# A change to a kernel

A Trainium2 kernel in raw Bass. Each change is traced through the code before it is run; then its result is given, and at the end why.

## The inputs

From the reference program:

~~~python
kernel_name = 'mk_conv_preact_d4_conv_nhwc128_7b5b6c'
~~~

The reference program's inputs, by name, type and shape:

~~~text
x: float32 [2, 32, 128, 128]
L0_conv_wK: float32 [2, 1, 32, 16, 16, 2]
L0_conv_wKs: float32 [32, 1]
L0_conv_bKs: float32 [32]
L0_conv_wQ: float32 [2, 1, 32, 16, 16, 2]
L0_conv_wQs: float32 [32, 1]
L0_conv_bQs: float32 [32]
L0_conv_wV: float32 [2, 1, 32, 16, 16, 2]
L0_conv_wVs: float32 [32, 1]
L0_conv_bVs: float32 [32]
L0_conv_wP: float32 [2, 32, 1, 32, 32, 2]
L0_conv_wPs: float32 [1, 32]
L0_conv_bPs: float32 [1]
L0_conv_wM0: float32 [2, 1, 1, 32, 32, 2]
L0_conv_wM0s: float32 [1, 1]
L0_conv_bM0s: float32 [1]
L0_conv_wM1: float32 [2, 1, 1, 32, 32, 2]
L0_conv_wM1s: float32 [1, 1]
L0_conv_bM1s: float32 [1]
L0_conv_norm_g: float32 [6]
L0_conv_norm_b: float32 [6]
L1_conv_norm1_w: float32 [1]
L1_conv_norm1_b: float32 [1]
L1_conv_Kcw: float32 [1, 32, 32, 17, 2]
L1_conv_Ksw: float32 [32, 1]
L1_conv_Qcw: float32 [1, 32, 32, 17, 2]
L1_conv_Qsw: float32 [32, 1]
L1_conv_Vcw: float32 [1, 32, 32, 17, 2]
L1_conv_Vsw: float32 [32, 1]
L1_conv_Pcw: float32 [32, 1, 64, 33, 2]
L1_conv_Psw: float32 [1, 32]
L1_conv_attn_w: float32 [1]
L1_conv_attn_b: float32 [1]
L1_conv_norm2_w: float32 [1]
L1_conv_norm2_b: float32 [1]
L1_conv_m0cw: float32 [1, 1, 64, 33, 2]
L1_conv_m0sw: float32 [1, 1]
L1_conv_m1cw: float32 [1, 1, 64, 33, 2]
L1_conv_m1sw: float32 [1, 1]
L1_conv_mon_w: float32 [1]
L1_conv_mon_b: float32 [1]
L2_conv_bias: float32 [1, 32, 1, 1]
L2_conv_up_filter: float32 [1, 1, 12, 12]
L2_conv_dn_filter: float32 [1, 1, 12, 12]
L3_conv_weight_real: float32 [32, 32, 128, 65]
L3_conv_weight_imag: float32 [32, 32, 128, 65]
~~~

## The kernel

This version passes the check below. Parts that the changes do not touch are left out, as marked.

~~~python
import numpy as np
import concourse.bass as bass
from concourse import mybir
from contextlib import ExitStack
NIMG, B, T, H, W = 64, 2, 32, 128, 128
NH = 32
KY, KX, KC = 64, 33, 17
KQ = -(-KX // 4)
EPS = 1e-5
SLOPE, GAIN = 0.2, float(np.sqrt(2.0))
TAPS = 12
P_G, P_B, P_M0S, P_M1S, P_BM0, P_BM1, P_BP = 0, 6, 12, 13, 14, 15, 16
P_BQ, P_BK, P_QS, P_KS, P_PS, P_BV, P_VS, P_Q00, P_K00, P_P00 = range(32, 352, 32)
PROW = 352
C_FA, C_FB1, C_FB2, C_XB1, C_XB2 = 0, 128, 194, 260, 359
C_X21, C_X22, C_E, C_D, C_ID, C_ONE = 458, 558, 658, 786, 914, 1042
C_SR, C_SI, C_MASK = 1170, 1298, 1426
NCONST = 1428
K_FA, K_FB, K_E, K_DC, K_DS, K_ID, K_ROW, K_FLIP = 0, 256, 451, 963, 1091, 1219, 1347, 1351
NCONST3 = 1479
def shape_constants():
    pix = np.arange(128)
# ... lines 23 to 32 left out
    for n, at in ((0, C_XB1), (1, C_XB2)):
        t[:, at:at + 99] = np.c_[re[n], im[n] - re[n], re[n] + im[n]]
    for n, at in ((0, C_X21), (1, C_X22)):
# ... lines 36 to 44 left out
    for at, sign in ((C_SR, 1), (C_SI, -1)):
# ... lines 46 to 67 left out
def build(nc, io):
    f32, bf16 = mybir.dt.float32, mybir.dt.bfloat16
    ALU, ACT, AX = mybir.AluOpType, mybir.ActivationFunctionType, mybir.AxisListType
    mult, add, sub, amax = ALU.mult, ALU.add, ALU.subtract, ALU.max
    NL = 2
    NLINE = 52
    ctx = ExitStack()
    with ctx:
        SB = 53200
        sb = ctx.enter_context(nc.sbuf_tensor("sb", [128, SB], f32))
        bank = [ctx.enter_context(nc.psum_tensor(f"bank{i}", [128, 512], f32)) for i in range(8)]
        scratch_xn = nc.dram_tensor("scratch_xn", [NIMG, H, W], f32)
        scratch_ln = nc.dram_tensor("scratch_ln", [NLINE * 256], f32)
        scratch_x = nc.dram_tensor("scratch_x", [NIMG, H, W], f32)
        scratch_xb = nc.dram_tensor("scratch_xb", [NIMG, 3, KX, KY], f32)
        def sem(name):
            return ctx.enter_context(nc.semaphore(name))
        def at(off, dims, lo=0, hi=128, of=sb):
            pitch = SB if of is sb else 512
            return bass.AP(tensor=of, offset=off + lo * pitch, ap=[[pitch, hi - lo]] + [list(d) for d in dims])
        def pat(bk, off, dims, lo=0, hi=128):
            return at(off, dims, lo, hi, bank[bk])
        XR, XA, FF, CST = 0, 8192, 16384, 24576
        SEL = CST + NCONST
        SM = SEL + 512
        PR = SM
        ST = PR + 2 * PROW
        MS, DV, SQ, QQ, VS = ST + 384, ST + 448, ST + 576, ST + 704, ST + 832
        S0, C0, S1, C1, S2, C2 = (ST + 896 + 64 * i for i in range(6))
        S3, C3, S5, C5 = (S2 + 128 + 16 * i for i in range(4))
        RW = C5 + 16
        R_GO, R_CT, R_SS, R_Q0, R_K0, R_TMP = (RW + 32 * i for i in range(6))
        D0 = RW + 192
        EPSC = D0 + 1
        VP = D0 + 2
        WM = VP + 4
        WI = WM + 2 * 2 * 66
        U = WI + 2 * 66
        AF, BP = U, U + 1632
        AT = AF
        MB, MT = BP + 3168, BP + 3232
        V0 = MT + 64
        assert V0 + 17728 <= SB, V0
        NQ = KQ * KY
        PW, VW, VF = V0, V0 + 2 * NQ, V0 + 4 * NQ
        BF = VF + 128
        PARTS = [BF + 3 * NQ + i * (3 * NQ // 2) for i in range(3)]
        QK, QKF, QT = V0 + 12864, V0 + 15040, V0 + 15168
        assert QT + 1088 + 64 <= V0 + 17728 and PARTS[2] + 3 * NQ // 2 <= QK
        GG, XB, X2 = V0, V0 + 8192, V0 + 14528
        TX, TG, ZZ = V0, V0 + 3264, V0 + 8192
        SC, TP = ZZ + 512, ZZ + 1536
        XT = V0
        XC, BX, SY, ZC = V0, V0 + 1536, V0 + 4608, V0 + 8832
        YR = ZC + 1024
        assert YR + KX * 192 <= SB
        HH = U
        GR, SP, T1, T2, ZM = HH + 8192, HH + 10496, HH + 11024, HH + 11552, HH + 12080
        NP_ = W + 6
        XP, MAT, YY = XA, XA + NIMG * NP_, U
        LN = XA
        BI, TP2, CS = WM, LN + NLINE * 256, LN + NLINE * 256 + 288
        Y_N, Y_B, Y_A = NP_, 4 * NP_, 8 * NP_
        G3 = SEL
        XM = (2 * 8320, G3 + 3 * 4096)
        CK = XM[1] + 64 * 130
        XQ = CK + NCONST3
        TT = XQ + 2 * 2080
        WB = (0, 8320)
        YM, YT = G3, 0
        Z3, XO, OO = G3 + 8320, G3, G3 + 2048
        assert TT + 640 <= SB and Z3 + 2048 <= XM[1] and XM[0] + 8320 <= G3
        def cst(col, n, lo=0, hi=128):
            return sb[lo:hi, CST + col:CST + col + n]
        def par(L, col, lo=0, hi=128):
            return sb[lo:hi, PR + L * PROW + col:PR + L * PROW + col + 1]
        names = """x_loaded consts_loaded weights_loaded sel_cast
            stat_sums mean_ready var_in var_ready std_ready dve_order pool_order act_order
            gn_ready xn_ready a_form b_form hi_ready r1_ready mid_ready r2_ready lo_ready parts_moved a_psum
            g_psum g_ready x2_psum x2_ready xb_psum xb_ready sym_psum xb_stored xn_stored
            zero_t t_ready z_ready z_used gout_psum exp_in exp_ready
            mix_ready mixT_psum mixT_ready attn_ready attnT_psum attnT_ready xt_loaded
            skip_psum skip_used skip_done xc_loaded0 xc_loaded1 rep_psum bx_ready comb_ready bx_used acc_used sy_psum sy_ready
            zi_psum zi_ready p_psum p_used
            an_ready ga_psum ga_ready gb_psum gb_used sp_ready zc_psum zc_ready h_psum h_ready
            att_var att_std pre_gelu gelu_ready x_done
            taps_loaded lines_made lines_stored mats_loaded bias_loaded flip_psum mats_ready xp2_ready pads_ready
            up_psum up_copied y_ready dn_psum x2_done x2_stored
            k_loaded g3_psum g3_ready g3_neg xm_psum xm_ready w_loaded0 w_loaded1
            xq_zero xq_ready y3_psum t_part t_sum y3_kept ty_psum ty_ready z3_psum z3_ready o_psum o_ready xo_loaded0 xo_loaded1 xo_loaded2 xo_loaded3 o_stored0 o_stored1""".split()
        S = {n: sem(n) for n in names}
        class Rounds:
            def __init__(self):
                self.n = 0
        dve_r, pe_r, act_r = Rounds(), Rounds(), Rounds()
        order = {"dve": 0, "pool": 0, "act": 0}
        def link(ins, eng, who):
            order[who] += 1
            ins.then_inc(S[who + "_order"], 1)
            eng.wait_ge(S[who + "_order"], order[who])
        block = ctx.enter_context(nc.Block())
        def pe_mean(pe, C):
            pe.wait_ge(S["stat_sums"], pe_r.n + 1)
            nc.tensor.matmul(bank[7][:, 0:C], cst(C_ONE, 128), sb[:, MS:MS + C], start=True, stop=True).then_inc(S["mean_ready"], 1)
        def pe_var(pe, C):
            pe.wait_ge(S["var_in"], pe_r.n + 1)
            nc.tensor.matmul(bank[7][:, 64:64 + C], cst(C_ONE, 128), sb[:, VS:VS + C], start=True, stop=True).then_inc(S["var_ready"], 1)
            pe_r.n += 1
        def act_std(act, C):
            act.wait_ge(S["var_ready"], act_r.n + 1)
            nc.scalar.activation(bank[7][:, 128:128 + C], bank[7][:, 64:64 + C], ACT.Sqrt, bias=sb[:, EPSC:EPSC + 1]).then_inc(S["std_ready"], 1)
            act_r.n += 1
        def dve_sums(dve, C, st=ST):
            nc.vector.tensor_tensor(sb[:, MS:MS + C], at(st + 1, [[6, C]]), at(st + 4, [[6, C]]), add).then_inc(S["stat_sums"], 1)
        def dve_var_in(dve, C, st=ST):
            dve.wait_ge(S["mean_ready"], dve_r.n + 1)
            two = [[2, C], [1, 2]]
            link(nc.vector.tensor_tensor(at(DV, two), at(st + 1, [[6, C], [3, 2]]), pat(7, 0, [[1, C], [0, 2]]), sub), dve, "dve")
            link(nc.vector.tensor_tensor(at(SQ, two), at(DV, two), at(DV, two), mult), dve, "dve")
            link(nc.vector.scalar_tensor_tensor(at(QQ, two), at(st + 2, [[6, C], [3, 2]]), 1 / 64, at(SQ, two), mult, add), dve, "dve")
            nc.vector.tensor_tensor(sb[:, VS:VS + C], at(QQ, [[2, C]]), at(QQ + 1, [[2, C]]), add).then_inc(S["var_in"], 1)
        def dve_rstd(dve, C):
            dve.wait_ge(S["std_ready"], dve_r.n + 1)
            link(nc.vector.reciprocal(bank[7][:, 128:128 + C], bank[7][:, 128:128 + C]), dve, "dve")
            dve_r.n += 1
        def whole_round(eng, who, C):
            if who == "dve":
                dve_sums(eng, C); dve_var_in(eng, C); dve_rstd(eng, C)
            elif who == "pe":
                pe_mean(eng, C); pe_var(eng, C)
            else:
                act_std(eng, C)
        MEAN, VAR, RSTD = 0, 64, 128
        def affine(dve, L, g, b, C, s_at, c_at, extra=None):
            link(nc.vector.tensor_scalar(sb[:, s_at:s_at + C], bank[7][:, RSTD:RSTD + C], par(L, g), None, mult), dve, "dve")
            link(nc.vector.tensor_tensor(sb[:, c_at:c_at + C], bank[7][:, MEAN:MEAN + C], sb[:, s_at:s_at + C], mult), dve, "dve")
            link(nc.vector.tensor_scalar(sb[:, c_at:c_at + C], sb[:, c_at:c_at + C], -1.0, par(L, b), mult, add), dve, "dve")
            if extra is not None:
                link(nc.vector.tensor_scalar(sb[:, c_at:c_at + C], sb[:, c_at:c_at + C], extra, None, add), dve, "dve")
        def group_norm(dve, k):
            if k == 3:
                dve.wait_ge(S["x2_done"], 16)
            elif k >= 1:
                dve.wait_ge(S["x_done"], 4 * k)
            for b in range(B):
                for g in range(32):
                    last = nc.vector.bn_stats(sb[:, ST + (b * 32 + g) * 6:ST + (b * 32 + g) * 6 + 6],
                                              at(XR + b * 4096 + 4 * g, [[128, 32], [1, 4]]))
            link(last, dve, "dve")
            whole_round(dve, "dve", 64)
            if k == 0:
                dve.wait_ge(S["lines_stored"], 16)
            if k == 2:
                dve.wait_ge(S["bias_loaded"], 16)
                link(nc.vector.tensor_copy(bank[7][:, 192:256], sb[:, BI:BI + 64]), dve, "dve")
                for b in range(B):
                    img, pad = [[128, 32], [4, 32], [1, 4]], [[NP_, 32], [4, 32], [1, 4]]
                    grp, o = [[0, 32], [1, 32], [0, 4]], XP + 32 * NP_ * b + 3
                    link(nc.vector.tensor_tensor(at(o, pad), at(XR + b * 4096, img), pat(7, MEAN + b * 32, grp), sub), dve, "dve")
                    link(nc.vector.tensor_tensor(at(o, pad), at(o, pad), pat(7, RSTD + b * 32, grp), mult), dve, "dve")
                    row = [[NP_, 32], [1, 128]]
                    last = nc.vector.tensor_tensor(at(o, row), at(o, row), pat(7, 192 + b * 32, [[1, 32], [0, 128]]), add)
                last.then_inc(S["xp2_ready"], 1)
                return
            for b in range(B):
                img = [[128, 32], [4, 32], [1, 4]]
                grp = [[0, 32], [1, 32], [0, 4]]
                link(nc.vector.tensor_tensor(at(XA + b * 4096, img), at(XR + b * 4096, img), pat(7, MEAN + b * 32, grp), sub), dve, "dve")
                last = nc.vector.tensor_tensor(at(XA + b * 4096, img), at(XA + b * 4096, img), pat(7, RSTD + b * 32, grp), mult)
                if b == 0:
                    link(last, dve, "dve")
            last.then_inc(S["gn_ready"], 1)
            dve.wait_ge(S["gn_ready"], min(k + 1, 3))
        def image_stats(dve, src, n0, n1, st=ST):
            for j, n in enumerate(range(n0, n1)):
                last = nc.vector.bn_stats(sb[:, st + 6 * j:st + 6 * j + 6], sb[:, src + n * 128:src + n * 128 + 128])
            link(last, dve, "dve")
        def scale_images(src, dst, n0, n1, s_at, c_at):
            for n in range(n0, n1):
                last = nc.vector.tensor_scalar(sb[:, dst + n * 128:dst + n * 128 + 128], sb[:, src + n * 128:src + n * 128 + 128],
                                               sb[:, s_at + n - n0:s_at + n - n0 + 1], sb[:, c_at + n - n0:c_at + n - n0 + 1], mult, add)
            return last
        NKP = 17
        NU = NIMG // 4
        UPS = [(a, b) for a in range(2) for b in range(2)]
        @block.sync
        def _(sp):
            sp.dma_start(sb[0:1, TP2:TP2 + 288], io["taps"]).then_inc(S["taps_loaded"], 16)
            for q in range(4):
                sp.dma_start(at(XR + q * 2048, [[128, 16], [1, 128]]), io["x"][16 * q:16 * q + 16].rearrange("n h w -> h n w")).then_inc(S["x_loaded"], 16)
            sp.dma_start(cst(0, NCONST), io["cst"]).then_inc(S["consts_loaded"], 16)
            sp.dma_start(sb[:, PR:PR + 2 * PROW], bass.AP(tensor=io["prow"].tensor, offset=io["prow"].offset, ap=[[0, 128], [1, 2 * PROW]])).then_inc(S["consts_loaded"], 16)
            sp.dma_start(sb[:, VP:VP + 4], io["vsps"]).then_inc(S["consts_loaded"], 16)
            sp.dma_start(at(WM, [[132, 2], [66, 2], [1, 66]]), io["wm"].rearrange("l j p c -> p l j c")).then_inc(S["consts_loaded"], 16)
            sp.dma_start(sb[0:96, V0 + 16384:V0 + 16384 + 1024], io["sel"]).then_inc(S["consts_loaded"], 16)
# ... lines 263 to 302 left out
            def load_chunk(c, k):
                for part in range(2):
                    for a in range(2):
                        src = bass.AP(tensor=w[part].tensor, offset=a * 64 * 65 + c * 260, ap=[[32 * 8320, 32], [8320, 32], [1, 260]])
                        lo = 64 * part + 32 * a
                        sp.dma_start(at(WB[k], [[260, 32], [1, 260]], lo, lo + 32), src).then_inc(S[f"w_loaded{k}"], 16)
# ... lines 309 to 336 left out
        def _(gp):
            def tt(o, a, b_, op):
                link(nc.gpsimd.tensor_tensor(o, a, b_, op), gp, "pool")
            def ts(o, a, s1, s2, o1, o2=ALU.bypass):
                link(nc.gpsimd.tensor_scalar(o, a, s1, s2, o1, o2) if s2 is not None else nc.gpsimd.tensor_scalar(o, a, s1, None, o1), gp, "pool")
            gp.wait_ge(S["taps_loaded"], 16)
            one = lambda off, dims: at(off, dims, 0, 1)
            nc.gpsimd.memset(sb[0:1, CS:CS + 168], 0.0)
# ... lines 345 to 356 left out
            nc.gpsimd.tensor_scalar(one(ln + 129, [[256, 12], [-1, 6]]), one(d + 12, [[1, 12], [24, 6]]), GAIN, None, mult)
            nc.gpsimd.tensor_scalar(one(ln + 12 * 256 + 130, [[256, 12], [-1, 6]]), one(d, [[1, 12], [24, 6]]), GAIN, None, mult).then_inc(S["lines_made"], 1)
            gp.wait_ge(S["consts_loaded"], 80)
            for L in range(NL):
                gp.wait_ge(S["weights_loaded"], 80 * (L + 1))
                q, k = QK, QK + 1088
                for j in range(4):
# ... lines 364 to 380 left out
                ts(sb[:, AF + 32:AF + 96], sb[:, AF + 32:AF + 96], cst(C_MASK, 1), 64.0, mult, mult)
                nc.gpsimd.tensor_tensor(at(AF, fa), at(AF + 32, fa), at(AF + 64, fa), add).then_inc(S["a_form"], 1)
                n = NQ
                w_v, w_p = sb[:, VP + 2 * L:VP + 2 * L + 1], sb[:, VP + 2 * L + 1:VP + 2 * L + 2]
# ... lines 385 to 390 left out
                col = lambda o: sb[:, o:o + n]
                ts(col(fr), col(pr), w_v, None, mult)
                ts(col(fi), col(pi), w_v, None, mult)
                for o, a, c, op in ((fr, vr, pr, add), (fr, vi, pi, sub), (fi, vr, pi, add), (fi, vi, pr, add)):
                    tt(col(tmp), col(a), col(c), mult)
                    tt(col(o), col(o), col(tmp), op)
                for o, a in ((fr, vr), (fi, vi)):
                    ts(col(tmp), col(a), w_p, None, mult)
                    tt(col(o), col(o), col(tmp), add)
                nc.gpsimd.tensor_tensor(col(BF), col(fr), col(fi), add).then_inc(S["b_form"], 1)
                gp.wait_ge(S["b_form"], L + 1)
                f = sb[:, BF:BF + 3 * n]
                part = lambda i: sb[:, PARTS[i]:PARTS[i] + 3 * n // 2].bitcast(bf16)
                gp.wait_ge(S["hi_ready"], L + 1)
                nc.gpsimd.tensor_tensor(f, f, part(0), sub).then_inc(S["r1_ready"], 1)
                gp.wait_ge(S["mid_ready"], L + 1)
                nc.gpsimd.tensor_tensor(f, f, part(1), sub).then_inc(S["r2_ready"], 1)
                gp.wait_ge(S["xb_psum"], 13 * (L + 1))
                gp.wait_ge(S["x2_psum"], 8 * (L + 1))
                nc.gpsimd.memset(sb[:, TX:TX + 5312], 0.0)
                nc.gpsimd.memset(sb[0:64, MB:MB + 64], 0.0).then_inc(S["zero_t"], 1)
                for kp in range(NKP):
                    n = 128 if kp < NKP - 1 else 64
                    for c in range(8):
                        k = (L * NKP + kp) * 8 + c
                        form = lambda f: at(BX + 768 * (k % 4) + f * n, [[3 * n, 2], [1, n]])
                        gp.wait_ge(S["bx_ready"], k + 1)
                        if c % 2 == 0:
                            nc.gpsimd.tensor_tensor(form(2), form(0), form(2), sub)
                        nc.gpsimd.tensor_tensor(form(1), form(0), form(1), add).then_inc(S["comb_ready"], 1)
                for k in range(L * 32, L * 32 + 32):
                    b_ = k % 2
                    gp.wait_ge(S["gb_used"], k + 1)
                    if k >= 2:
                        gp.wait_ge(S["zc_psum"], k - 1)
                    nc.gpsimd.tensor_tensor(sb[:, SP + 264 * b_:SP + 264 * b_ + 264], sb[:, T1 + 264 * b_:T1 + 264 * b_ + 264],
                                            sb[:, T2 + 264 * b_:T2 + 264 * b_ + 264], add).then_inc(S["sp_ready"], 1)
            gp.wait_ge(S["x_done"], 8)
            nc.gpsimd.memset(at(XP, [[NP_, 64], [131, 2], [1, 3]]), 0.0)
            nc.gpsimd.memset(at(YY, [[NP_, 32], [131, 2], [1, 3]]), 0.0).then_inc(S["pads_ready"], 1)
            gp.wait_ge(S["k_loaded"], 16)
            nc.gpsimd.memset(sb[:, XQ:XQ + 4160], 0.0).then_inc(S["xq_zero"], 1)
            gp.wait_ge(S["xq_zero"], 1)
            gp.wait_ge(S["xm_ready"], 64)
            def spread(c, e, first=False):
                if not first:
                    gp.wait_ge(S["y3_psum"], 5 * c - 5)
                for lo in range(0, 128, 32):
                    a = lo // 32 % 2
                    last = nc.gpsimd.tensor_copy(at(XQ + 2080 * e + 2 * a, [[8, 260], [4, 2], [1, 2]], lo, lo + 32),
                                                 at(XM[0] + 520 * c, [[2, 260], [XM[1] - XM[0], 2], [1, 2]], lo, lo + 32))
                last.then_inc(S["xq_ready"], 1)
            spread(0, 0, True)
            spread(1, 1, True)
            with gp.Fori(1, 8) as it:
                spread(2 * it, 0)
                spread(2 * it + 1, 1)
        def round_at(i):
            out = []
            if (i - 7) % 4 == 0 and 0 <= (i - 7) // 4 < 8:
                out.append(("first", (i - 7) // 4))
            if (i - 8) % 4 == 0 and 4 <= (i - 8) // 4 < 8:
                out.append(("second", (i - 8) // 4))
            return out
        @block.scalar
        def _(act):
            act.wait_ge(S["consts_loaded"], 80)
            nc.scalar.activation(sb[0:96, SEL:SEL + 512].bitcast(bf16), sb[0:96, V0 + 16384:V0 + 16384 + 1024], ACT.Copy).then_inc(S["sel_cast"], 1)
            act.wait_ge(S["sel_cast"], 2)
            for L in range(NL):
                whole_round(act, "act", 64)
                whole_round(act, "act", 64)
                act.wait_ge(S["b_form"], L + 1)
# ... lines 464 to 492 left out
                def rows_copy(kp):
                    kk = L * NKP + kp
                    act.wait_ge(S["sy_psum"], kk + 1)
                    cols = 2 if kp < NKP - 1 else 1
                    nc.scalar.activation(at(SY + 2 * kp, [[33, 2], [1, cols], [66, 64]]), pat(4 + kk % 2, 0, [[128, 2], [64, cols], [1, 64]]),
                                         ACT.Copy).then_inc(S["sy_ready"], 1)
                for kp in range(NKP):
                    kk = L * NKP + kp
                    cols = 2 if kp < NKP - 1 else 1
                    if kp:
                        rows_copy(kp - 1)
# ... lines 504 to 509 left out
                    last.then_inc(S["acc_used"], 1)
                rows_copy(NKP - 1)
                for u in range(NU):
                    k = L * NU + u
                    act.wait_ge(S["zi_psum"], k + 1)
                    if u >= 2:
                        act.wait_ge(S["p_psum"], k - 1)
                    nc.scalar.activation(sb[0:66, ZC + 512 * (u % 2):ZC + 512 * (u % 2) + 512], bank[4][0:66, :], ACT.Copy).then_inc(S["zi_ready"], 1)
                whole_round(act, "act", 64)
                act.wait_ge(S["att_var"], L + 1)
                nc.scalar.activation(sb[:, DV:DV + 64], sb[:, QQ:QQ + 64], ACT.Sqrt, bias=sb[:, EPSC:EPSC + 1]).then_inc(S["att_std"], 1)
                for i in range(38):
                    k = L * 32 + i
                    if i < 32:
                        o = GR + 768 * (k % 3)
                        bk = (0, 4)[k % 2]
                        act.wait_ge(S["ga_psum"], k + 1)
                        if k >= 3:
                            act.wait_ge(S["gb_psum"], k - 2)
                        nc.scalar.activation(at(o, [[192, 4], [1, 128]]), pat(bk, 0, [[128, 4], [1, 128]]), ACT.Copy)
                        nc.scalar.activation(at(o + 128, [[192, 4], [1, 64]]), pat(bk, 0, [[128, 4], [1, 64]]), ACT.Copy, scale=-1.0).then_inc(S["ga_ready"], 1)
                    if round_at(i):
                        act_std(act, 16)
                    if 0 <= i - 2 < 32:
                        k = L * 32 + i - 2
                        act.wait_ge(S["zc_psum"], k + 1)
                        if k >= 2:
                            act.wait_ge(S["h_psum"], k - 1)
                        nc.scalar.activation(sb[0:66, ZM + 512 * (k % 2):ZM + 512 * (k % 2) + 512], bank[(2, 6)[k % 2]][0:66, :], ACT.Copy).then_inc(S["zc_ready"], 1)
                    if 0 <= i - 3 < 32:
                        k = L * 32 + i - 3
                        o = HH + 512 * ((i - 3) % 16)
                        act.wait_ge(S["h_psum"], k + 1)
                        nc.scalar.activation(sb[:, o:o + 512], bank[3][:, :], ACT.Copy).then_inc(S["h_ready"], 1)
                    gg = (i - 9) // 4
                    if (i - 9) % 4 == 0 and 0 <= gg < 4:
                        act.wait_ge(S["pre_gelu"], L * 4 + gg + 1)
                        nc.scalar.activation(sb[:, FF + 2048 * gg:FF + 2048 * gg + 2048], sb[:, HH + 2048 * gg:HH + 2048 * gg + 2048], ACT.Gelu).then_inc(S["gelu_ready"], 1)
            def copy_up(g, e, ab, first=False):
                act.wait_ge(S["up_psum"], 4 * g + ab + 1)
                if ab == 0 and not first:
                    act.wait_ge(S["dn_psum"], g - 1)
                a, b = UPS[ab]
                nc.scalar.activation(at(YY + e * 2 * Y_A + a * Y_A + b * Y_B + 3, [[Y_N, 4], [1, 128]]), bank[ab][:, :], ACT.Copy).then_inc(S["up_copied"], 1)
# ... lines 554 to 566 left out
            for b in range(B):
# ... lines 568 to 574 left out
                for u in range(32):
                    act.wait_ge(S["xm_psum"], 32 * b + u + 1)
                    nc.scalar.activation(at(XM[b] + 520 * (u // 2) + 4 * (u % 2), [[8, 65], [2, 2], [1, 2]]),
                                         pat(2 + u % 2, 0, [[1, 65], [130, 2], [65, 2]]), ACT.Copy).then_inc(S["xm_ready"], 1)
            def keep(c, first=False):
                for g in range(5):
                    n = 16 if g < 4 else 1
                    act.wait_ge(S["t_sum"], 5 * c + g + 1)
                    nc.scalar.activation(at(YM + 16 * 64 * g + 4 * c, [[64, n], [4160, 2], [1, 4]]), at(TT + 128 * g, [[8, n], [4, 2], [1, 4]]),
                                         ACT.Copy).then_inc(S["y3_kept"], 1)
# ... lines 585 to 600 left out
        def _(pe):
# ... lines 602 to 604 left out
            for L in range(NL):
# ... lines 606 to 674 left out
                def rep(i):
                    kp, c = seq[i]
                    n = 128 if kp < NKP - 1 else 64
                    k = L * len(seq) + i
                    if i >= 3:
                        pe.wait_ge(S["bx_ready"], k - 2)
                    moving = sb[0:96, BP:BP + 3168].bitcast(bf16)
                    moving = bass.AP(tensor=moving.tensor, offset=moving.offset + 128 * kp, ap=[list(moving.ap[0]), [2112, 3], [1, n]])
                    mm(bank[i % 3][:, 0:3 * n], sb[0:96, SEL:SEL + 512].bitcast(bf16)[:, 128 * c:128 * c + 128], moving, start=True, stop=True).then_inc(S["rep_psum"], 1)
                def to_rows(kp):
                    kk = L * NKP + kp
                    pe.wait_ge(S["acc_used"], kk + 1)
                    if kk >= 2:
                        pe.wait_ge(S["sy_ready"], kk - 1)
                    cols = 2 if kp < NKP - 1 else 1
                    for half in range(2):
                        for j in range(cols):
                            o = YR + 192 * (2 * kp + j) + 64 * half
                            last = nc.tensor.transpose(bank[4 + kk % 2][:, 64 * (2 * half + j):64 * (2 * half + j) + 64], sb[0:64, o:o + 128], cst(C_ID, 64, 0, 64))
                    last.then_inc(S["sy_psum"], 1)
# ... lines 695 to 740 left out
                for i in range(38):
# ... lines 742 to 756 left out
                    if 0 <= i - 1 < 32:
                        k = L * 32 + i - 1
                        pe.wait_ge(S["ga_ready"], k + 1)
                        if k >= 2:
                            pe.wait_ge(S["gb_used"], k - 1)
                        for j in range(4):
                            o = GR + 768 * (k % 3) + 192 * j
# ... lines 764 to 769 left out
                    if 0 <= i - 2 < 32:
                        k = L * 32 + i - 2
                        pe.wait_ge(S["sp_ready"], k + 1)
                        if k >= 2:
                            pe.wait_ge(S["zc_ready"], k - 1)
                        for j in range(4):
                            o = SP + 264 * (k % 2) + 66 * j
                            last = mm(bank[(2, 6)[k % 2]][0:66, 128 * j:128 * j + 128], sb[:, o:o + 66], cst(C_E, 128), start=True, stop=True)
                        last.then_inc(S["zc_psum"], 1)
                    if 0 <= i - 3 < 32:
                        k = L * 32 + i - 3
# ... lines 781 to 786 left out
                        last.then_inc(S["h_psum"], 1)
            def up(g, e, first=False):
                for ab, (a, b) in enumerate(UPS):
                    if not first:
                        pe.wait_ge(S["y_ready"], 4 * g + ab - 3)
                    shifts = range(-3 + b, 4)
                    for dq in shifts:
                        m = MAT + ((a * 2 + b) * 7 + dq + 3) * 128
                        last = mm(bank[ab][:, :], sb[:, m:m + 128], at(XP + 4 * NP_ * g + 3 + dq, [[NP_, 4], [1, 128]]), start=dq == shifts[0], stop=dq == 3)
                    last.then_inc(S["up_psum"], 1)
            def down(g, e, first=False):
                pe.wait_ge(S["y_ready"], 4 * g + 4)
                if not first:
                    pe.wait_ge(S["x2_done"], g - 1)
                for a in range(2):
                    for j in range(TAPS):
                        b = (j + 1) % 2
                        dq = (j - 5 - b) // 2
                        m = MAT + (28 + 12 * a + j) * 128
                        last = mm(bank[4 + e][:, :], sb[:, m:m + 128], at(YY + e * 2 * Y_A + a * Y_A + b * Y_B + 3 + dq, [[Y_N, 4], [1, 128]]),
                                  start=a + j == 0, stop=a == 1 and j == TAPS - 1)
                last.then_inc(S["dn_psum"], 1)
# ... lines 809 to 854 left out
            COPIES = 3
            def modes_chunk(c, k, first=False):
                pe.wait_ge(S["xq_ready"], c + 1)
                pe.wait_ge(S[f"w_loaded{k}"], 32 * (c - k) + 64)
                for g in range(5):
                    if not first:
                        pe.wait_ge(S["t_sum"], 5 * c + g - 4)
                    for j in range(16 if g < 4 else 1):
                        kx = 16 * g + j
                        n = min(COPIES, 16 - j)
                        last = mm(bank[g][:, 32 * j:32 * (j + n)], at(WB[k] + kx, [[65, 128]]), at(XQ + 2080 * k + 32 * kx, [[0, n], [1, 32]]), start=True, stop=True)
                    last.then_inc(S["y3_psum"], 1)
# ... lines 867 to 873 left out
            for u in range(33):
                if u >= 2:
                    pe.wait_ge(S["ty_ready"], u - 1)
                for j in range(4 if u < 32 else 2):
                    o = 4160 * (u // 16) + 64 * (4 * (u % 16) + j) if u < 32 else 4160 * j + 64 * 64
                    last = nc.tensor.transpose(bank[u % 2][0:64, 128 * j:128 * j + 128], sb[:, YM + o:YM + o + 64], ck(K_ID, 128))
                last.then_inc(S["ty_psum"], 1)
            pe.wait_ge(S["ty_ready"], 33)
            for u in range(NU + 1):
# ... lines 883 to 893 left out
                if u >= 1:
# ... lines 895 to 899 left out
                        dst = bank[4 + u % 2][:, 128 * j:128 * j + 128]
                        mm(dst, sb[0:65, o:o + 128], ck(K_DC, 128, 65), start=True, stop=False)
                        last = mm(dst, sb[0:65, o + 128:o + 256], ck(K_DS, 128, 65), start=False, stop=True)
                    last.then_inc(S["o_psum"], 1)
        @block.vector
        def _(dve):
            v = nc.vector
            def L_(ins):
                link(ins, dve, "dve")
            v.memset(sb[:, EPSC:EPSC + 1], EPS).then_inc(S["sel_cast"], 1)
            dve.wait_ge(S["x_loaded"], 64)
            dve.wait_ge(S["consts_loaded"], 80)
            for L in range(NL):
                group_norm(dve, L)
                image_stats(dve, XA, 0, NIMG)
                whole_round(dve, "dve", 64)
                affine(dve, L, P_G, P_B, 64, S0, C0)
                scale_images(XA, FF, 0, NIMG, S0, C0).then_inc(S["xn_ready"], 1)
                row = lambda p: sb[:, PR + L * PROW + p:PR + L * PROW + p + 32]
                R = lambda r: sb[:, r:r + 32]
                L_(v.scalar_tensor_tensor(R(R_GO), row(P_QS), 64.0, row(P_KS), mult, mult))
                for r, w00, ws, bs in ((R_Q0, P_Q00, P_QS, P_BQ), (R_K0, P_K00, P_KS, P_BK)):
                    L_(v.tensor_tensor(R(r), row(w00), row(ws), add))
                    L_(v.scalar_tensor_tensor(R(r), R(r), par(L, P_B), row(bs), mult, add))
                L_(v.scalar_tensor_tensor(R(R_CT), R(R_Q0), 64.0, R(R_K0), mult, mult))
                L_(v.tensor_tensor(R(R_SS), row(P_PS), row(P_VS), mult))
                L_(v.tensor_tensor(R(R_TMP), row(P_P00), row(P_PS), add))
                L_(v.tensor_tensor(R(R_TMP), R(R_TMP), row(P_BV), mult))
                L_(v.tensor_reduce(sb[:, D0:D0 + 1], R(R_TMP), AX.X, add))
                L_(v.tensor_tensor(sb[:, D0:D0 + 1], sb[:, D0:D0 + 1], par(L, P_BP), add))
                dve.wait_ge(S["sym_psum"], L + 1)
                L_(v.tensor_copy(at(X2 + 83, [[100, 32], [16, 2]]), pat(6, 0, [[1, 32], [32, 2]])))
                L_(v.tensor_scalar(at(X2 + 51, [[100, 32]]), at(X2 + 51, [[100, 32]]), cst(C_MASK + 1, 1), None, mult))
                L_(v.tensor_tensor(at(X2 + 17, [[100, 32]]), at(X2 + 51, [[100, 32]]), at(X2, [[100, 32]]), sub))
                L_(v.tensor_tensor(at(X2 + 34, [[100, 32]]), at(X2 + 51, [[100, 32]]), at(X2, [[100, 32]]), add))
                dve.wait_ge(S["zero_t"], L + 1)
                for b in range(B):
                    p = dict(lo=64 * b, hi=64 * b + 64)
                    for f, src, scale in ((0, 34, 1.0), (1, 51, 1.0), (2, 0, -1.0)):
                        v.tensor_scalar(at(TX + 64 * f + 32 * b, [[192, KC], [1, 32]], **p), at(X2 + src, [[1, KC], [100, 32]], **p), scale, None, mult)
                    for ri in range(2):
                        v.tensor_scalar(at(TG + 64 * ri + 32 * b, [[128, 15], [1, 32]], **p), at(X2 + 68 + 16 * ri, [[1, 15], [100, 32]], **p), 2.0, None, mult)
                        last = v.tensor_copy(at(TG + 64 * ri + 32 * b + 15 * 128, [[1, 32]], **p), at(X2 + 83 + 16 * ri, [[100, 32]], **p))
                last.then_inc(S["t_ready"], 1)
# ... lines 944 to 975 left out
                v.tensor_copy(at(AT, a2), pat(2, 0, [[32, 16], [1, 32]]))
                v.tensor_scalar(at(AT + 32, a2), pat(2, 0, [[32, 16], [1, 32]]), -1.0, None, mult).then_inc(S["attnT_ready"], 1)
                dve.wait_ge(S["mixT_psum"], L + 1)
                v.tensor_copy(sb[0:64, MT:MT + 64], bank[6][0:64, 0:64]).then_inc(S["mixT_ready"], 1)
# ... lines 980 to 988 left out
                for kp in range(NKP):
                    n = 128 if kp < NKP - 1 else 64
                    kk = L * NKP + kp
                    dve.wait_ge(S[f"xc_loaded{kk % 2}"], 32 * (kk // 2 + 1))
# ... lines 993 to 1006 left out
                affine(dve, L, P_G + 1, P_B + 1, 64, S1, C1)
                L_(v.tensor_tensor(sb[:, QQ:QQ + 64], bank[7][:, VAR:VAR + 64], sb[:, S1:S1 + 64], mult))
                v.tensor_tensor(sb[:, QQ:QQ + 64], sb[:, QQ:QQ + 64], sb[:, S1:S1 + 64], mult).then_inc(S["att_var"], 1)
                dve.wait_ge(S["att_std"], L + 1)
                L_(v.reciprocal(sb[:, DV:DV + 64], sb[:, DV:DV + 64]))
                L_(v.tensor_tensor(sb[:, S2:S2 + 64], sb[:, DV:DV + 64], sb[:, S1:S1 + 64], mult))
                L_(v.tensor_scalar(sb[:, S2:S2 + 64], sb[:, S2:S2 + 64], par(L, P_G + 2), None, mult))
                L_(v.tensor_tensor(sb[:, C2:C2 + 64], bank[7][:, MEAN:MEAN + 64], sb[:, S2:S2 + 64], mult))
                L_(v.tensor_scalar(sb[:, C2:C2 + 64], sb[:, C2:C2 + 64], -1.0, par(L, P_B + 2), mult, add))
                wm = lambda j, ri: WM + (2 * L + j) * 66 + 33 * ri
                for j in range(2):
                    v.tensor_scalar(sb[:, WI + 66 * j:WI + 66 * j + 33], sb[:, wm(j, 1):wm(j, 1) + 33], -1.0, None, mult)
                    L_(v.tensor_copy(sb[:, WI + 66 * j + 33:WI + 66 * j + 66], sb[:, wm(j, 1):wm(j, 1) + 33]))
                for g in range(4):
                    scale_images(XA, FF, 16 * g, 16 * g + 16, S2 + 16 * g, C2 + 16 * g).then_inc(S["an_ready"], 1)
                for i in range(38):
                    for kind, gg in round_at(i):
                        dve_var_in(dve, 16, ST + 96 * (gg % 2) if kind == "first" else ST + 192)
                    if 0 <= i - 1 < 32:
                        k = L * 32 + i - 1
                        j = (i - 1) // 16
                        bk = (1, 5)[k % 2]
                        dve.wait_ge(S["gb_psum"], k + 1)
                        if k >= 2:
                            dve.wait_ge(S["sp_ready"], k - 1)
                        out = [[66, 4], [33, 2], [1, 33]]
                        v.tensor_tensor(at(T1 + 264 * (k % 2), out), pat(bk, 0, out), at(wm(j, 0), [[0, 4], [0, 2], [1, 33]]), mult)
                        v.tensor_tensor(at(T2 + 264 * (k % 2), out), pat(bk, 33, [[66, 4], [-33, 2], [1, 33]]),
                                        at(WI + 66 * j, [[0, 4], [33, 2], [1, 33]]), mult).then_inc(S["gb_used"], 1)
                    for kind, gg in round_at(i):
                        dve_rstd(dve, 16)
                        j, g = gg // 4, gg % 4
                        h, f, a = HH + 2048 * g, FF + 2048 * g, XA + 2048 * g
                        if kind == "first":
                            affine(dve, L, P_G + 3 + j, P_B + 3 + j, 16, S3, C3, par(L, (P_BM0, P_BM1)[j]))
                            L_(scale_images(h, h, 0, 16, S3, C3))
                            last = v.scalar_tensor_tensor(sb[:, h:h + 2048], sb[:, f:f + 2048], par(L, (P_M0S, P_M1S)[j]), sb[:, h:h + 2048], mult, add)
                            if j == 0:
                                last.then_inc(S["pre_gelu"], 1)
                            else:
                                L_(last)
                                image_stats(dve, h, 0, 16, ST + 192)
                                dve_sums(dve, 16, ST + 192)
                        else:
                            affine(dve, L, P_G + 5, P_B + 5, 16, S5, C5)
                            L_(v.tensor_tensor(sb[:, C5:C5 + 16], sb[:, C5:C5 + 16], sb[:, C1 + 16 * g:C1 + 16 * g + 16], add))
# ... lines 1053 to 1069 left out
            def sloped(g, e, ab):
                dve.wait_ge(S["up_copied"], 4 * g + ab + 1)
                a, b = UPS[ab]
                y = at(YY + e * 2 * Y_A + a * Y_A + b * Y_B + 3, [[Y_N, 4], [1, 128]])
                v.scalar_tensor_tensor(y, pat(ab, 0, [[128, 4], [1, 128]]), SLOPE, y, mult, amax).then_inc(S["y_ready"], 1)
            def residual(g, e):
                dve.wait_ge(S["dn_psum"], g + 1)
                x = at(XR + 512 * g, [[1, 512]])
                v.tensor_tensor(x, bank[4 + e][:, :], x, add).then_inc(S["x2_done"], 1)
# ... lines 1079 to 1093 left out
            for b in range(B):
                dve.wait_ge(S["g3_ready"], 16 * b + 16)
                v.tensor_scalar(at(G3 + 128, [[192, 64], [1, 64]]), at(G3, [[192, 64], [1, 64]]), -1.0, None, mult).then_inc(S["g3_neg"], 1)
            def own_rows(c, first=False):
                for g in range(5):
                    n = 16 if g < 4 else 1
# ... lines 1100 to 1104 left out
                    col = lambda e: pat(g, 8 * e, [[32, n], [1, 8]])
                    v.tensor_scalar(t, col(0), row(0), None, mult).then_inc(S["t_part"], 1)
                    dve.wait_ge(S["t_part"], 15 * c + 3 * g + 1)
                    v.scalar_tensor_tensor(t, col(1), row(1), t, mult, add).then_inc(S["t_part"], 1)
# ... lines 1109 to 1121 left out
def kernel(**inputs):
# ... lines 1123 to 1127 left out
    def modes(w, columns):
        out = np.zeros((w.shape[0], KY, columns, 2), f32)
        r = w.shape[1] // 2
        out[:, :r, :w.shape[2]], out[:, KY - r:, :w.shape[2]] = w[:, :r], w[:, r:]
        return out
    def flipped(w):
        return w[:, -np.arange(KY) % KY, 0]
    def quarters(w):
        out = np.zeros((NH, 2, 4 * KQ, KY), f32)
        out[:, :, :w.shape[2]] = w.transpose(0, 3, 2, 1)
        return out.reshape(NH, 2, 4, -1).transpose(2, 0, 1, 3).reshape(4 * NH, -1)
# ... lines 1139 to 1164 left out
    arrays = {"x": a["x"].reshape(NIMG, H, W), "cst": cst, "cst3": cst3, "w3r": a["L3_conv_weight_real"], "w3i": a["L3_conv_weight_imag"],
              "bias": np.tile(a["L2_conv_bias"].reshape(1, T), (1, B)), "taps": np.concatenate([a["L2_conv_up_filter"].reshape(1, -1), a["L2_conv_dn_filter"].reshape(1, -1)], axis=1),
              "sel": sel, "prow": np.stack(prow), "vsps": np.tile(np.stack(vsps, axis=1), (4, 1)), "qk": np.stack(qk),
# ... lines 1168 to 1170 left out
    io = {k: nc.dram_tensor("in_" + k, v.shape, mybir.dt.from_np(v.dtype), kind="ExternalInput").ap() for k, v in arrays.items()}
    io["out"] = nc.dram_tensor("out_0", (NIMG, H, W), mybir.dt.float32, kind="ExternalOutput").ap()
# ... lines 1173 to 1176 left out
~~~

## The check

Each version is built for the chip and then run in the instruction-level simulator with its race detector on. The run must end, and the outputs must be finite and agree with the reference within bounds. A version can fail by a data race, a semaphore race, a deadlock, NaN or inf, wrong values, a read of memory that it has not written, or a refusal by the build. The simulator fills memory that was never written with NaN and refuses most reads of bytes that still belong to an earlier tile.

## Change 1, to the kernel above

~~~diff
--- before.py
+++ after.py
@@ -99,7 +99,8 @@
         R_GO, R_CT, R_SS, R_Q0, R_K0, R_TMP = (RW + 32 * i for i in range(6))
         D0 = RW + 192
         EPSC = D0 + 1
-        VP = D0 + 2
+        GV, RS = D0 + 3, D0 + 19
+        VP = RS + 16
         WM = VP + 4
         WI = WM + 2 * 2 * 66
         U = WI + 2 * 66
@@ -142,7 +143,7 @@
         def par(L, col, lo=0, hi=128):
             return sb[lo:hi, PR + L * PROW + col:PR + L * PROW + col + 1]
         names = """x_loaded consts_loaded weights_loaded sel_cast
-            stat_sums mean_ready var_in var_ready std_ready dve_order pool_order act_order
+            stat_sums mean_ready var_in var_ready std_ready var_sb rstd_sb dve_order pool_order act_order
             gn_ready xn_ready a_form b_form hi_ready r1_ready mid_ready r2_ready lo_ready parts_moved a_psum
             g_psum g_ready x2_psum x2_ready xb_psum xb_ready sym_psum xb_stored xn_stored
             zero_t t_ready z_ready z_used gout_psum exp_in exp_ready
@@ -159,7 +160,7 @@
         class Rounds:
             def __init__(self):
                 self.n = 0
-        dve_r, pe_r, act_r = Rounds(), Rounds(), Rounds()
+        dve_r, pe_r, act_r, std_r = Rounds(), Rounds(), Rounds(), Rounds()
         order = {"dve": 0, "pool": 0, "act": 0}
         def link(ins, eng, who):
             order[who] += 1
@@ -177,6 +178,14 @@
             act.wait_ge(S["var_ready"], act_r.n + 1)
             nc.scalar.activation(bank[7][:, 128:128 + C], bank[7][:, 64:64 + C], ACT.Sqrt, bias=sb[:, EPSC:EPSC + 1]).then_inc(S["std_ready"], 1)
             act_r.n += 1
+        def gp_rstd(gp, n):
+            gp.wait_ge(S["var_sb"], n)
+            nc.gpsimd.tensor_tensor(sb[:, RS:RS + 16], sb[:, GV:GV + 16], at(EPSC + 1, [[0, 16]]), ALU.pow).then_inc(S["rstd_sb"], 1)
+        def dve_small_rstd(dve, n):
+            dve_r.n += 1
+            dve.wait_ge(S["var_ready"], dve_r.n)
+            nc.vector.tensor_scalar(sb[:, GV:GV + 16], bank[7][:, VAR:VAR + 16], EPS, None, add).then_inc(S["var_sb"], 1)
+            dve.wait_ge(S["rstd_sb"], n)
         def dve_sums(dve, C, st=ST):
             nc.vector.tensor_tensor(sb[:, MS:MS + C], at(st + 1, [[6, C]]), at(st + 4, [[6, C]]), add).then_inc(S["stat_sums"], 1)
         def dve_var_in(dve, C, st=ST):
@@ -187,9 +196,10 @@
             link(nc.vector.scalar_tensor_tensor(at(QQ, two), at(st + 2, [[6, C], [3, 2]]), 1 / 64, at(SQ, two), mult, add), dve, "dve")
             nc.vector.tensor_tensor(sb[:, VS:VS + C], at(QQ, [[2, C]]), at(QQ + 1, [[2, C]]), add).then_inc(S["var_in"], 1)
         def dve_rstd(dve, C):
-            dve.wait_ge(S["std_ready"], dve_r.n + 1)
+            dve.wait_ge(S["std_ready"], std_r.n + 1)
             link(nc.vector.reciprocal(bank[7][:, 128:128 + C], bank[7][:, 128:128 + C]), dve, "dve")
             dve_r.n += 1
+            std_r.n += 1
         def whole_round(eng, who, C):
             if who == "dve":
                 dve_sums(eng, C); dve_var_in(eng, C); dve_rstd(eng, C)
@@ -199,7 +209,8 @@
                 act_std(eng, C)
         MEAN, VAR, RSTD = 0, 64, 128
         def affine(dve, L, g, b, C, s_at, c_at, extra=None):
-            link(nc.vector.tensor_scalar(sb[:, s_at:s_at + C], bank[7][:, RSTD:RSTD + C], par(L, g), None, mult), dve, "dve")
+            rstd = bank[7][:, RSTD:RSTD + C] if C == 64 else sb[:, RS:RS + 16]
+            link(nc.vector.tensor_scalar(sb[:, s_at:s_at + C], rstd, par(L, g), None, mult), dve, "dve")
             link(nc.vector.tensor_tensor(sb[:, c_at:c_at + C], bank[7][:, MEAN:MEAN + C], sb[:, s_at:s_at + C], mult), dve, "dve")
             link(nc.vector.tensor_scalar(sb[:, c_at:c_at + C], sb[:, c_at:c_at + C], -1.0, par(L, b), mult, add), dve, "dve")
             if extra is not None:
@@ -250,6 +261,13 @@
         NKP = 17
         NU = NIMG // 4
         UPS = [(a, b) for a in range(2) for b in range(2)]
+        def round_at(i):
+            out = []
+            if (i - 7) % 4 == 0 and 0 <= (i - 7) // 4 < 8:
+                out.append(("first", (i - 7) // 4))
+            if (i - 8) % 4 == 0 and 4 <= (i - 8) // 4 < 8:
+                out.append(("second", (i - 8) // 4))
+            return out
         @block.sync
         def _(sp):
             sp.dma_start(sb[0:1, TP2:TP2 + 288], io["taps"]).then_inc(S["taps_loaded"], 16)
@@ -418,13 +436,19 @@
                         if c % 2 == 0:
                             nc.gpsimd.tensor_tensor(form(2), form(0), form(2), sub)
                         nc.gpsimd.tensor_tensor(form(1), form(0), form(1), add).then_inc(S["comb_ready"], 1)
-                for k in range(L * 32, L * 32 + 32):
-                    b_ = k % 2
-                    gp.wait_ge(S["gb_used"], k + 1)
-                    if k >= 2:
-                        gp.wait_ge(S["zc_psum"], k - 1)
-                    nc.gpsimd.tensor_tensor(sb[:, SP + 264 * b_:SP + 264 * b_ + 264], sb[:, T1 + 264 * b_:T1 + 264 * b_ + 264],
-                                            sb[:, T2 + 264 * b_:T2 + 264 * b_ + 264], add).then_inc(S["sp_ready"], 1)
+                rounds = L * 12
+                for i in range(1, 38):
+                    for r in round_at(i):
+                        rounds += 1
+                        gp_rstd(gp, rounds)
+                    if i - 1 < 32:
+                        k = L * 32 + i - 1
+                        b_ = k % 2
+                        gp.wait_ge(S["gb_used"], k + 1)
+                        if k >= 2:
+                            gp.wait_ge(S["zc_psum"], k - 1)
+                        nc.gpsimd.tensor_tensor(sb[:, SP + 264 * b_:SP + 264 * b_ + 264], sb[:, T1 + 264 * b_:T1 + 264 * b_ + 264],
+                                                sb[:, T2 + 264 * b_:T2 + 264 * b_ + 264], add).then_inc(S["sp_ready"], 1)
             gp.wait_ge(S["x_done"], 8)
             nc.gpsimd.memset(at(XP, [[NP_, 64], [131, 2], [1, 3]]), 0.0)
             nc.gpsimd.memset(at(YY, [[NP_, 32], [131, 2], [1, 3]]), 0.0).then_inc(S["pads_ready"], 1)
@@ -445,13 +469,6 @@
             with gp.Fori(1, 8) as it:
                 spread(2 * it, 0)
                 spread(2 * it + 1, 1)
-        def round_at(i):
-            out = []
-            if (i - 7) % 4 == 0 and 0 <= (i - 7) // 4 < 8:
-                out.append(("first", (i - 7) // 4))
-            if (i - 8) % 4 == 0 and 4 <= (i - 8) // 4 < 8:
-                out.append(("second", (i - 8) // 4))
-            return out
         @block.scalar
         def _(act):
             act.wait_ge(S["consts_loaded"], 80)
@@ -516,6 +533,7 @@
                         act.wait_ge(S["p_psum"], k - 1)
                     nc.scalar.activation(sb[0:66, ZC + 512 * (u % 2):ZC + 512 * (u % 2) + 512], bank[4][0:66, :], ACT.Copy).then_inc(S["zi_ready"], 1)
                 whole_round(act, "act", 64)
+                act_r.n += 12
                 act.wait_ge(S["att_var"], L + 1)
                 nc.scalar.activation(sb[:, DV:DV + 64], sb[:, QQ:QQ + 64], ACT.Sqrt, bias=sb[:, EPSC:EPSC + 1]).then_inc(S["att_std"], 1)
                 for i in range(38):
@@ -528,8 +546,6 @@
                             act.wait_ge(S["gb_psum"], k - 2)
                         nc.scalar.activation(at(o, [[192, 4], [1, 128]]), pat(bk, 0, [[128, 4], [1, 128]]), ACT.Copy)
                         nc.scalar.activation(at(o + 128, [[192, 4], [1, 64]]), pat(bk, 0, [[128, 4], [1, 64]]), ACT.Copy, scale=-1.0).then_inc(S["ga_ready"], 1)
-                    if round_at(i):
-                        act_std(act, 16)
                     if 0 <= i - 2 < 32:
                         k = L * 32 + i - 2
                         act.wait_ge(S["zc_psum"], k + 1)
@@ -906,6 +922,7 @@
             v = nc.vector
             def L_(ins):
                 link(ins, dve, "dve")
+            v.memset(sb[:, EPSC + 1:EPSC + 2], -0.5)
             v.memset(sb[:, EPSC:EPSC + 1], EPS).then_inc(S["sel_cast"], 1)
             dve.wait_ge(S["x_loaded"], 64)
             dve.wait_ge(S["consts_loaded"], 80)
@@ -1019,6 +1036,7 @@
                     L_(v.tensor_copy(sb[:, WI + 66 * j + 33:WI + 66 * j + 66], sb[:, wm(j, 1):wm(j, 1) + 33]))
                 for g in range(4):
                     scale_images(XA, FF, 16 * g, 16 * g + 16, S2 + 16 * g, C2 + 16 * g).then_inc(S["an_ready"], 1)
+                small = L * 12
                 for i in range(38):
                     for kind, gg in round_at(i):
                         dve_var_in(dve, 16, ST + 96 * (gg % 2) if kind == "first" else ST + 192)
@@ -1034,7 +1052,8 @@
                         v.tensor_tensor(at(T2 + 264 * (k % 2), out), pat(bk, 33, [[66, 4], [-33, 2], [1, 33]]),
                                         at(WI + 66 * j, [[0, 4], [33, 2], [1, 33]]), mult).then_inc(S["gb_used"], 1)
                     for kind, gg in round_at(i):
-                        dve_rstd(dve, 16)
+                        small += 1
+                        dve_small_rstd(dve, small)
                         j, g = gg // 4, gg % 4
                         h, f, a = HH + 2048 * g, FF + 2048 * g, XA + 2048 * g
                         if kind == "first":
~~~

### Trace

1. Hunks in order.
- Layout: GV = D0+3, RS = D0+19, VP = RS+16; everything from VP to the V0 family moves up 33 floats.
- Names: semaphores `var_sb` and `rstd_sb`; Python counter `std_r`.
- New helpers `gp_rstd` (Pool pow from GV to RS) and `dve_small_rstd` (bank 7 VAR to GV, then a wait).
- `dve_rstd` now counts with `std_r`.
- `affine` reads RS when C is not 64.
- `round_at` moves ahead of the engine blocks.
- The Pool loop becomes `range(1, 38)` with rounds interleaved.
- ACT drops `act_std(act, 16)` and adds `act_r.n += 12`.
- DVE gains a -0.5 memset at EPSC+1, and the loop uses `small`.

2. Layout. SM = 24576+1428+512 = 26516, ST = 27220, S0 = 28116, S3 = 28500, RW = 28564, D0 = 28756, EPSC = 28757. So -0.5 sits at 28758, GV is 28759–28774, RS is 28775–28790, VP = 28791. No overlap. The loads of VP and WM data use those names as destinations, so the DMA follows the move. U = 29191 and V0 = 34119; V0+17728 = 51847 against 53200. That leaves 1353 floats, or 5412 bytes. YR ends at 34119+9856+6336 = 50311. The asserts hold.

3. Do moved buffers cross into fixed ones? XP/MAT are based on XA and end at 16768+52*128 = 23424, below CST. YY = U runs 29191 to 33479. The late family (G3 = 26004, XM[1] = 38292, CK = 46612, XQ = 48091) is not moved. It overlapped the L-phase buffers and YY before the change as well, so it must be phase-ordered. A 33-float shift moves no edge listed here onto a new region: YY's end 33479 stays inside the G3 span, ZM's end 42295 stays between XM[1] and CK. The odd start U is still 4-byte aligned, and the bf16 bitcasts stay on 2-byte multiples.

4. The -0.5 constant. `v.memset(sb[:, EPSC + 1:EPSC + 2], -0.5)` has no increment. Can the Pool read it too early? Pool first reads it after `var_sb` reaches 1, raised by a DVE instruction far later in the same queue. The Trainium skill states that the VectorE queue is strict FIFO and that the next op does not start until the pipe empties; it warns that this does not make a same-engine read-after-write safe. Here the reader is another engine, and between the memset and the `var_sb` increment DVE passes many `link` waits on later instructions. The old DMA into that address, VP, is now at 28791, so it does not overwrite the constant.

5. Round counts. `round_at` gives "first" at i = 7, 11, …, 35 (eight) and "second" at 24, 28, 32, 36 (four), never two at one i. That is 12 per L. In the L loop, ACT has three 64-wide rounds. After the third, `act_r.n += 12` takes it from 3 to 15 before L=1, so the next wait is `var_ready >= 16`. PE raises it to 15 by the end of L=0 and to 16 in L=1's group norm. On DVE, `dve_r.n` goes up once per small round in `dve_small_rstd`: first small round of L=0, 3 to 4, waiting `var_ready >= 4`, PE's fourth variance. `dve_var_in` ran before that with `mean_ready >= dve_r.n + 1` = 4. Consistent. `std_ready` is now raised only by 64-wide rounds: 3 after L=0; `std_r.n` is 3 and the next wait is 4. Matches.

6. `var_sb`/`rstd_sb`. DVE's `small` and Pool's `rounds` both start at L*12 and step at the same i. First: i=7, n=1. Middle: i=24, where firsts at 7, 11, 15, 19, 23 make 5, so n=6 on both. Last: i=36, n=12; in L=1, 24. Each semaphore has one incrementing engine, in order.

7. Buffer reuse. Pool reads GV at round n; DVE rewrites GV at n+1 only after `dve.wait_ge(S["rstd_sb"], n)`. Pool writes RS at n+1 after `var_sb` n+1, which DVE raises after `affine` of round n, whose RS reader is linked with a wait. `affine` reads RS after `rstd_sb` n. Both directions are closed.

8. Bank 7. DVE's read of VAR waits for `var_ready`. PE's next write there is the next mean, behind `stat_sums`, raised on DVE after the prior round's linked affine and after `rstd_sb`, which cannot rise before the VAR read completed. For the round at i=24 the printed `dve_sums(dve, 16, ST + 192)` comes at i=23 after affine. For "first" rounds the sums are in left-out lines (1053–1069 probably), not decidable in place; MEAN was already read there by affine under the same need. ACT no longer touches bank 7 inside the loop, so a party is removed.

9. Deadlock question. Pool at i=7 now blocks on `var_sb` before doing add item 6. DVE at i=7: `dve_var_in`, wait `gb_psum` 7, wait `sp_ready >= 5` (L=0, k=6; Pool finished items 0–4 at i=5), then `gb_used`, then `var_ready` 4, then `var_sb` 1. None of these needs item 6. PE at i=7 needs `sp_ready >= 6` for zc item 5, done by Pool at i=6. PE's zc of item 6 comes at PE i=8, after its round at i=7 if the round sits in iteration 7 (its lines are left out). At i=24 the same: DVE needs items to index 21, PE item 22, Pool has done it at i=23. At i=36 Pool has no add and only waits for the round, and DVE has no gb part. The chain ends without a loop. Pool then enters L=1 later than before, and nothing printed in L=0's tail needs L=1 Pool work.

10. Removed ACT wait. `act_std` waited `var_ready` in the loop. Did that protect another ACT write? ACT's HH write for item 16 (i=19) onto group 0 follows Gelu at i=9, gated by `pre_gelu` after DVE used that group. GR writes wait `gb_psum`, ZM writes wait `h_psum`, Gelu's FF write follows `pre_gelu`. In L=1 ACT begins with `act_std` waiting for `var_ready` 16, which follows all DVE small rounds. Each keeps its own wait.

11. Operand legality. Pool touches only SBUF (GV, RS, constant), satisfying the PSUM ban; the DVE reads one PSUM tensor with an immediate. The third Pool operand has step 0, a legal read repetition in [step, count] form, as DVE already uses. Whether the Pool accepts `ALU.pow` the Trainium skill does not say; no printed line rules it out. Values: (var + 1e-5)^-0.5 with var a mean of squares, positive, so no NaN; it equals the old reciprocal of sqrt(var + EPS). The PSUM to SBUF move is fp32.

12. Semaphores: about 118 names become 120, against the 256 on the core, of which some are reserved. `round_at` is now defined before every block that uses it.

13. Weighing. No certain fault is found. The riskiest new access is Pool's write to RS against DVE's affine reading it; `gp.wait_ge(S["var_sb"], n)` after linked affines and `dve.wait_ge(S["rstd_sb"], n)` close it. The remaining doubts are the pow operation on that engine and the left-out PE round lines. The forecast is a pass.

Verdict before the run: it passes the check (chance of passing: 85 in 100).

### Result

The version passed the check.

## Why change 1 passed

A near version deadlocked:

~~~text
DeadlockException: Deadlock detected!
simulate(): machine quiescent with 58 timeline(s) still parked — deadlock:
  core 0 I-12584: parked on SemWait { wait: SyncWait { sync_type: semaphore, id: 108, ant_name: Some("std_ready"), wait_mode: sem_ge_imm, wait_value: Some(16), wait_reg: None }, receive_overhead_ns: 7 }
  core 0 I-149: parked on SemWait { wait: SyncWait { sync_type: semaphore, id: 118, ant_name: Some("hi_ready"), wait_mode: sem_ge_imm, wait_value: Some(2), wait_reg: None }, receive_overhead_ns: 0 }
[cut]
~~~

From that version to this one:

~~~diff
--- before.py
+++ after.py
@@ -161,5 +161,5 @@
             def __init__(self):
                 self.n = 0
-        dve_r, pe_r, act_r = Rounds(), Rounds(), Rounds()
+        dve_r, pe_r, act_r, std_r = Rounds(), Rounds(), Rounds(), Rounds()
         order = {"dve": 0, "pool": 0, "act": 0}
         def link(ins, eng, who):
@@ -197,7 +197,8 @@
             nc.vector.tensor_tensor(sb[:, VS:VS + C], at(QQ, [[2, C]]), at(QQ + 1, [[2, C]]), add).then_inc(S["var_in"], 1)
         def dve_rstd(dve, C):
-            dve.wait_ge(S["std_ready"], dve_r.n + 1)
+            dve.wait_ge(S["std_ready"], std_r.n + 1)
             link(nc.vector.reciprocal(bank[7][:, 128:128 + C], bank[7][:, 128:128 + C]), dve, "dve")
             dve_r.n += 1
+            std_r.n += 1
         def whole_round(eng, who, C):
             if who == "dve":
~~~

The easiest place to break is the count behind `std_ready`. The change removes `act_std(act, 16)` from the ACT loop, so the twelve small rounds of each L no longer raise `std_ready`, while `dve_small_rstd` still does `dve_r.n += 1` because `mean_ready` and `var_ready` still count them. One counter can no longer serve both.

The passing version waits with `dve.wait_ge(S["std_ready"], std_r.n + 1)` and raises `std_r.n` only in `dve_rstd`. After L=0 it is 3, and the next wait is 4. ACT's first square root of L=1 supplies 4: `act_r.n += 12` makes its wait `var_ready >= 16`, the variance round then due.

The near version kept `dve_r.n + 1`. After L=0 that is 3 + 12 + 1 = 16, and the message shows exactly `std_ready` parked at `wait_value: Some(16)`. ACT can bring it only to 4 before DVE must move on, so the machine stops. The `hi_ready` wait at 2, whose engine the message does not name, is likely a consequence, since it belongs to L=1.

The deciding rule comes from the code and the message: a ge-wait may count only increments that are still issued. For the new buffers, `var_sb` and `rstd_sb` order GV and RS in both directions.

The trace in hindsight. The forecast was right. Step 5 decided it: it recounts `std_ready` as 3 after L=0, with `std_r.n` 3 and the next wait 4, the place where the near version waits for 16. Step 7 closes the GV and RS reuse. Step 13 names the RS access as the riskiest; the near run shows the separate `std_r` count to be at least as fragile.

Steps 3, 8 and 9 lean on unseen matter: phase order of overlapping buffers, the place of the first rounds' sums, and PE's round position. The pass settles these for the simulator, as it does whether Pool accepts `ALU.pow` there; a chip run is not run.

To carry over. When a change removes one engine's increments for some rounds but keeps those rounds on other semaphores, recount every wait target that shares a round counter, across the boundary into the next outer iteration.
